# A change to a kernel

A Trainium2 kernel in raw Bass. Each change is traced through the code before it is run; then its result is given, and at the end why.

## The inputs

From the reference program:

~~~python
kernel_name = 'mk_seq_preln_d2_jaxref_r8_08bd29'
~~~

The reference program's inputs, by name, type and shape:

~~~text
L0_attn_x: float32 [4, 512, 128]
L0_attn_w_qkv: float32 [128, 384]
L0_attn_scale: float32 [16, 1, 1]
L0_attn_w_out: float32 [128, 128]
L0_attn_b_out: float32 [128]
L0_ffn_router_w: float32 [128, 16]
L0_ffn_router_b: float32 [16]
L0_ffn_w1: float32 [16, 128, 256]
L0_ffn_b1: float32 [16, 256]
L0_ffn_w2: float32 [16, 256, 128]
L0_ffn_b2: float32 [16, 128]
L1_attn_W_attn: float32 [3072, 128]
L1_attn_b_attn: float32 [3072]
L1_attn_W_proj: float32 [128, 1024]
L1_attn_b_proj: float32 [128]
L1_ffn_w_router: float32 [128, 8]
L1_ffn_w1: float32 [8, 128, 512]
L1_ffn_b1: float32 [8, 512]
L1_ffn_w2: float32 [8, 512, 128]
L1_ffn_b2: float32 [8, 128]
~~~

## The kernel

This version passes the check below. Parts that the changes do not touch are left out, as marked.

~~~python
import math
from contextlib import ExitStack
import numpy as np
import concourse.bass as bass
from concourse import mybir
F32 = mybir.dt.float32
F32R = mybir.dt.float32r
I32 = mybir.dt.int32
BF16 = mybir.dt.bfloat16
U32 = mybir.dt.uint32
ALU = mybir.AluOpType
ACT = mybir.ActivationFunctionType
AX = mybir.AxisListType
P = 128
# ... lines 15 to 22 left out
def apart(eng, passed):
    eng.sem_inc(passed, 1)
def lead(eng, sems):
    for sem in sems:
        eng.sem_inc(sem, LEAD)
class Steps:
    def __init__(self, it, per, before=0, per_trip=None):
# ... lines 30 to 38 left out
def build(nc, a, out):
    B, N, C = a["x"].shape
    NT = N // P
    T = B * NT
# ... lines 43 to 47 left out
    E0, _, I0 = a["w1_0"].shape
    E1 = a["w_all1"].shape[0]
    I1 = (a["w_all1"].shape[2] - 1) * P // (2 * P + 1)
    with ExitStack() as ctx:
# ... lines 52 to 56 left out
        ident = sb("ident", [P, P])
# ... lines 58 to 93 left out
        const_loaded = sem("const_loaded")
        scales_loaded = sem("scales_loaded")
        scales_ready = sem("scales_ready")
        consts = sem("consts")
        passed = sem("passed")
        vacant = sem("vacant")
        SLOTS_L1 = ((T * P - E1) // P + E1) * P
        sorted_x = nc.dram_tensor("sorted_x", [SLOTS_L1, 2 * C + 2], F32)
        shares = nc.dram_tensor("shares", [T * P // 512, E0, 512], F32)
        blank = sb("blank", [P, 2 * C + 2])
        CONST_LOADS = [
            (bo0, a["b_out"].partition_broadcast(P)),
            (bo1, a["b_proj"].partition_broadcast(P)), (bv1, a["b_v"]),
            (rw0, a["router_w"]), (rb0, a["router_b"].partition_broadcast(P)),
            (rw1, a["w_router"]), (b1t0, a["b1_0"]),
        ]
        SCALE_LOADS = [(scale_in, a["scale_rows"]), (rowmask, a["rowmask"]), (bqk_in, a["b_qk"])]
        with nc.Block() as block:
            @block.sync
            def _(sp):
                xd = a["x"].rearrange("b (t p) c -> p (b t) c", p=P)
                for q in range(4):
                    sp.dma_start(x_tok[:, q * T // 4:(q + 1) * T // 4, :],
                                 xd[:, q * T // 4:(q + 1) * T // 4, :]).then_inc(x_loaded, 16)
            @block.scalar
            def _(act):
                for dst, src in SCALE_LOADS:
                    act.dma_start(dst[:], src).then_inc(scales_loaded, 16)
            @block.gpsimd
            def _(pool):
                c = Steps(0, NCONST)
                for t, v in ((ident, 0.0), (strict, 1.0), (ones, 1.0), (notdiag, 1.0), (zero, 0.0),
                             (rneg, -1.0), (causal, 0.0)):
                    c.count(pool.memset(t[:], v).then_inc(consts, 1))
                pool.wait_ge(consts, c.done())
                last = slice(N - P, N)
                def select(t, cmp, fill, base, chan, step):
                    c.count(pool.affine_select(out=t, in_=t, compare_op=cmp, fill=fill, base=base,
                                             pattern=[[step, P]], channel_multiplier=chan).then_inc(consts, 1))
                select(ident[:], ALU.not_equal, 1.0, 0, 1, -1)
                select(strict[:], ALU.is_gt, 0.0, 0, -1, 1)
                select(notdiag[:], ALU.not_equal, 0.0, 0, 1, -1)
                select(rneg[:, last], ALU.is_gt, 0.0, 0, 1, -1)
                select(causal[:, last], ALU.is_ge, -MASKED, 0, 1, -1)
                c.count(pool.memset(blank[:, 0:2 * C + 1], 0.0).then_inc(consts, 1))
# ... lines 139 to 144 stand in the diff
                    return at.enter_context(nc.sbuf_tensor(f"r0_{name}", shape, dt))
                def s_(name):
                    return at.enter_context(nc.semaphore(f"r0_{name}"))
                RW = E0 + 4
                self.st = sbt("st", [P, T, 6])
                self.mv = sbt("mv", [P, T, 2])
                self.ve = sbt("ve", [P, T])
                self.sd = sbt("sd", [P, T])
                self.rs = sbt("rs", [P, T])
                self.power = sbt("power", [P, NT])
                self.xn = sbt("xn", [P, NT, C])
                self.xt = sbt("xt", [P, N])
                self.xt_hi = sbt("xt_hi", [P, T * P], F32R)
                self.xt_lo = sbt("xt_lo", [P, T * P], F32R)
                self.lg = sbt("lg", [P, T, E0])
                self.mx = sbt("mx", [P, T])
                self.pr = sbt("pr", [P, T, RW])
                self.pk = sbt("pk", [P, T, RW])
                self.top = sbt("top", [P, T, 8])
                self.sm = sbt("sm", [P, T])
                self.comb = sbt("comb", [P, B, E0, NT])
                self.comb_t = sbt("comb_t", [E0 * NT, B, P])
                self.share = sbt("share", [P, 2, B, N])
                self.w1s = sbt("w1s", [P, 2, I0])
                self.w2s = sbt("w2s", [P, 2, I0 // P, C])
                self.w1_hi = sbt("w1_hi", [P, 2, I0], F32R)
                self.w1_lo = sbt("w1_lo", [P, 2, I0], F32R)
                self.w2_hi = sbt("w2_hi", [P, 2, I0 // P, C], F32R)
                self.w2_lo = sbt("w2_lo", [P, 2, I0 // P, C], F32R)
                self.step = s_("step")
                self.var_ready = s_("var_ready")
                self.root_ready = s_("root_ready")
                self.root_step = s_("root_step")
                self.xn_ready = s_("xn_ready")
                self.xt_split = s_("xt_split")
                self.shifted = s_("shifted")
                self.router_exp = s_("router_exp")
                self.comb_ready = s_("comb_ready")
                self.comb_stored = s_("comb_stored")
                self.share_in = [s_("share_even"), s_("share_odd")]
                self.weights = [s_("weights_even"), s_("weights_odd")]
                self.w_split = s_("w_split")
                self.steps = 0
            def count(self, ins):
                self.steps += 1
# ... lines 190 to 202 left out
            def act_root(self, act, q):
                _, ts = self.tiles(q)
                act.wait_ge(self.var_ready, q + 1)
                act.activation(self.sd[:, ts], self.ve[:, ts], ACT.Sqrt).then_inc(self.root_ready, 1)
            def pool_root(self, pool, q):
                _, ts = self.tiles(q)
# ... lines 209 to 249 left out
            def dve_logits(self, dve, q, bank):
                _, ts = self.tiles(q)
                return dve.tensor_tensor(self.lg[:, ts, :], bank[:, 0:NT * E0].rearrange("p (t e) -> p t e", e=E0),
                                         rb0[:].unsqueeze(1).to_broadcast([P, NT, E0]), ALU.add)
            def dve_shift(self, dve, q):
                _, ts = self.tiles(q)
# ... lines 256 to 260 left out
            def act_exp(self, act, q):
                _, ts = self.tiles(q)
# ... lines 263 to 275 left out
            def dve_chosen(self, dve, q):
                _, ts = self.tiles(q)
# ... lines 278 to 285 left out
            def dve_shares(self, dve, q):
                _, ts = self.tiles(q)
# ... lines 288 to 305 left out
        def attention0(R):
            UNITS = 4
            PER = H // UNITS
            NU = B * UNITS
            ITEMS = PER * NT
            NS = NU * ITEMS
# ... lines 312 to 344 left out
            NSTEP = NS + 3 * ITEMS
# ... lines 346 to 356 left out
            with ExitStack() as at:
                def sbt(name, shape, dt=F32):
                    return at.enter_context(nc.sbuf_tensor(f"{name}_0", shape, dt))
                def s_(name):
                    return at.enter_context(nc.semaphore(f"{name}_0"))
# ... lines 362 to 389 left out
                s_bank = banks[0:4]
# ... lines 391 to 404 left out
                reduced = s_("reduced")
# ... lines 406 to 422 left out
                def pe_fill(pe, use):
# ... lines 424 to 426 left out
                    if kind == "x":
                        pe.wait_ge(xn_ready, n + 1)
                        for i in range(NT):
                            mm_ = pe.transpose(bank[:, i * P:(i + 1) * P], xn[:, i, :], ident[:])
# ... lines 431 to 441 left out
                    elif kind == "m":
                        pe.wait_ge(m_ready, n + 1)
                        for i in range(NT):
                            mm_ = pe.transpose(bank[:, i * P:(i + 1) * P], mm[:, n % 2, i, :], ident[:])
                    elif kind == "o":
                        pe.wait_ge(o_copied, n + 1)
                        for i in range(NT):
                            mm_ = pe.transpose(bank[:, i * P:(i + 1) * P], o_sb[:, n % 2, i * P:(i + 1) * P], ident[:])
                    elif kind == "y":
                        pe.wait_ge(f_dve, dve_no["o", UNITS * n + UNITS - 1])
                        for i in range(NT):
                            mm_ = pe.transpose(bank[:, i * P:(i + 1) * P], yn[:, n % 2, i, :], ident[:])
                    elif kind == "xr":
                        pe.wait_ge(R.xn_ready, n + 1)
                        for i in range(NT):
                            mm_ = pe.transpose(bank[:, i * P:(i + 1) * P], R.xn[:, i, :], ident[:])
# ... lines 458 to 463 left out
                    elif kind == "ct":
                        pe.wait_ge(R.comb_ready, n + 1)
                        mm_ = pe.transpose(bank[0:E0 * NT, 0:P], R.comb[:, n, :, :].rearrange("p e t -> p (e t)"), ident[:])
# ... lines 467 to 472 left out
                def pe_mask(pe, a):
# ... lines 474 to 478 left out
                    if a >= 4:
                        pe.wait_ge(reduced, a // 2 - 1)
                    pe.matmul(s_bank[a % 4][:, K - P:K], ident_b[:], (pen_rest if i else pen_top)[:], start=True,
                              stop=False, skip_group_check=True)
                def pe_score(pe, a):
                    U, j = divmod(a, ITEMS)
                    i, g = divmod(j, PER)
                    K = P * (i + 1)
                    rows = slice(32 * g, 32 * g + 32)
                    pe.matmul(s_bank[a % 4][:, 0:K], q1[rows, U % 2, i * P:K], kst[rows, U % 3, 0:K], start=False, stop=True,
                              skip_group_check=True).then_inc(scored, 1)
                def pe_shift(pe, c):
                    U, j = divmod(c, ITEMS)
                    kb, g = divmod(j, PER)
                    W = N - P * kb
                    rows = slice(32 * g, 32 * g + 32)
                    if j == 0:
                        pe.wait_ge(f_dve, dve_no["m", U])
                    if c >= 2:
                        pe.wait_ge(exped, c // 2)
                    pe.matmul(e_bank[c % 2][:, 0:W], kst[rows, U % 3, kb * P:(kb + 1) * P], q2[rows, U % 2, kb * P:N],
                              start=True, stop=True).then_inc(shifted, 1)
                def pe_pv(pe, r):
                    U, kb = divmod(r, NT)
                    b, u = divmod(U, UNITS)
                    pe.wait_ge(cleared, r + 1)
                    if kb == 0:
                        pe.wait_ge(f_act, act_no["v", b])
                        if U >= 1:
                            pe.wait_ge(o_copied, U)
                    for g in range(PER):
                        mm_ = pe.matmul(o_bank[32 * g:32 * g + VW, kb * P:N], v_aug[:, b % 2, kb, PER * u + g, :],
                                        pT[:, (PER * r + g) % PR, 0:N - kb * P], start=(kb == 0), stop=(kb == NT - 1),
                                        skip_group_check=True)
                    mm_.then_inc(pv_done, 1)
                def pe_program(pe):
                    pe.wait_ge(w_loaded[0], 64)
                    pe.wait_ge(preset, PRESETS)
                    for use in FIRST:
                        pe_fill(pe, use)
                    for s0 in range(0, NSTEP, 2):
                        both = (s0, s0 + 1)
                        for s in both:
                            if s < NS:
                                pe_mask(pe, s)
                        for s in both:
                            if s < NS:
# ... lines 526 to 531 stand in the diff
                            for use in fills_at(s):
                                pe_fill(pe, use)
                def dve_stats(dve, c, tiles):
                    t = slice(tiles[0], tiles[-1] + 1)
                    for i in tiles:
                        c.count(dve.bn_stats(st[:, i, :], x_tok[:, i, :]).then_inc(dve_step, 1))
                    dve.wait_ge(dve_step, c.done())
                    for i in tiles:
                        c.count(dve.bn_aggr(mv[:, i, :], st[:, i, :]).then_inc(dve_step, 1))
                    dve.wait_ge(dve_step, c.done())
                    dve.tensor_scalar(ve[:, t], mv[:, t, 1], EPS, None, ALU.add).then_inc(var_ready, 1)
                def dve_invert_root(dve, c, part, t, done=None):
                    dve.wait_ge(root_ready, part + 1)
                    c.count(dve.reciprocal(rs[:, t], sd[:, t]).then_inc(dve_step, 1))
                    dve.wait_ge(dve_step, c.done())
                    if done:
                        dve.sem_inc(done, 1)
                def dve_norm(dve):
                    for i in range(NT):
                        ins = dve.tensor_scalar(xn[:, i, :], x_tok[:, i, :], mv[:, i, 0:1], rs[:, i:i + 1],
                                                ALU.subtract, ALU.mult)
                    ins.then_inc(xn_ready, 1)
                def dve_drain(dve, use):
                    kind, n = use
                    bank = f_bank
                    if kind in ("q", "k"):
                        dve.wait_ge(f_act, act_no[use])
                    else:
                        dve.wait_ge(filled, fill_no[use] + 1)
                    if kind == "q":
                        if n >= 2:
                            dve.wait_ge(f_dve, dve_no["m", n - 2])
                        ins = dve.scalar_tensor_tensor(out=q1[:, n % 2, :], in0=bank[:],
                                                       scalar=bq[:, n % UNITS:n % UNITS + 1],
                                                       in1=high[:, 0, :].bitcast(F32), op0=ALU.mult, op1=ALU.add)
                    elif kind == "k":
                        if n >= 3:
                            dve.wait_ge(shifted, ITEMS * (n - 2))
                        ins = dve.scalar_tensor_tensor(out=kst[:, n % 3, :], in0=bank[:], scalar=rowmask[:, 4:5],
                                                       in1=high[:, 1, :].bitcast(F32), op0=ALU.mult, op1=ALU.add)
                    elif kind == "m":
                        if n >= 2:
                            dve.wait_ge(shifted, ITEMS * (n - 1))
                        ins = dve.tensor_tensor(q2[:, n % 2, :], bank[:], q1[:, n % 2, :].bitcast(F32), ALU.add)
                    elif kind == "o":
# ... lines 577 to 618 left out
                def dve_max(dve, a):
# ... lines 620 to 625 left out
                    dve.tensor_reduce(top[:, U % 2, i, g:g + 2], psum[:, a % 4:a % 4 + 2, 0:K], AX.X, ALU.max).then_inc(reduced, 1)
                def dve_program(dve):
# ... lines 628 to 641 left out
                    for s in range(NSTEP + 1):
# ... lines 643 to 645 left out
                        if s < NS and s % 2 == 0:
# ... lines 647 to 696 left out
                def act_program(act):
# ... lines 698 to 703 left out
                    for s in range(NSTEP + 1):
# ... lines 705 to 707 left out
                        if LAG <= s < NS + LAG and s % 2 == 0:
# ... lines 709 to 722 left out
                def pool_presets(pool):
                    pool.tensor_copy(ident_b[:], ident[:]).then_inc(preset, 1)
# ... lines 725 to 755 left out
                def pool_rows(pool, U):
                    rows = mm[:, U % 2, :, :].rearrange("p i (g w) -> p i g w", w=32)
                    pool.wait_ge(reduced, ITEMS // 2 * (U + 1))
# ... lines 759 to 807 left out
                with nc.Block() as block:
                    @block.sync
                    def _(sp):
# ... lines 811 to 822 left out
                    def _(pe):
                        pe_program(pe)
                    @block.vector
                    def _(dve):
                        dve_program(dve)
                    @block.scalar
                    def _(act):
                        act_program(act)
                    @block.gpsimd
                    def _(pool):
                        pool_program(pool)
        def attention1():
# ... lines 835 to 837 left out
            NS = B * SLOTS1
# ... lines 839 to 893 left out
            NSTEP = NS + OUT_AFTER
# ... lines 895 to 900 left out
            with ExitStack() as at:
                def sbt(name, shape, dt=F32):
                    return at.enter_context(nc.sbuf_tensor(f"{name}_1", shape, dt))
                def s_(name):
                    return at.enter_context(nc.semaphore(f"{name}_1"))
# ... lines 906 to 927 left out
                s_bank = banks[0:2]
# ... lines 929 to 970 left out
                def pe_fill(pe, use):
# ... lines 972 to 974 left out
                    if kind == "x":
                        pe.wait_ge(xn_ready, b + 1)
                        for i in range(NT):
                            mm = pe.transpose(bank[:, i * P:(i + 1) * P], xn[:, i, :], ident[:])
# ... lines 979 to 1001 left out
                    elif kind == "dec":
# ... lines 1003 to 1006 left out
                        if j:
                            pe.matmul(bank[:, 0:P * j], strict[:], rl[:, o:o + P * j], start=True, stop=False,
                                      skip_group_check=True)
                        for r in range(j):
                            mm = pe.matmul(bank[:, 0:P * (r + 1)], ones[:], rl[:, OFF[r]:OFF[r] + P * (r + 1)],
                                           start=False, stop=(r == j - 1), skip_group_check=True)
# ... lines 1013 to 1015 left out
                                           start=(ch == 0), stop=(ch == PAIRS - 1))
                    else:
                        t = b
                        pe.wait_ge(o_copied, 2 * t + 2)
                        for ch in range(PAIRS):
                            mm = pe.matmul(bank[:, 0:P], yt[:, t % 2, ch, :], wo[:, ch, :],
                                           start=(ch == 0), stop=(ch == PAIRS - 1))
                    mm.then_inc(filled, 1)
                def pe_score(pe, n):
                    b, i, p = place(n)
                    K = P * (i + 1)
                    if n:
                        pe.wait_ge(biased, 2 * n)
                    pe.wait_ge(f_act, act_no["k", b, p])
                    for h in range(2):
                        rows = slice(64 * h, 64 * h + 64)
                        pe.matmul(s_bank[h][:, 0:K], q_sb[rows, b % 2, p, i * P:K], k_sb[rows, b % 2, p, 0:K],
                                  start=True, stop=True).then_inc(scored, 1)
                def pe_turn(pe, n):
                    _, i, _ = place(n)
                    for h in range(2):
                        pe.wait_ge(normed, 2 * n + h + 1)
                        if n:
                            pe.wait_ge(pt_ready, 2 * (n - 1) + h + 1)
                        for kb in range(i + 1):
                            mm = pe.transpose(t_bank[h][:, kb * P:(kb + 1) * P],
                                              probs[:, (2 * n + h) % PR, kb * P:(kb + 1) * P], ident[:])
                        mm.then_inc(turned, 1)
                def pe_pv(pe, n):
                    b, i, p = place(n)
                    pe.wait_ge(pt_ready, 2 * n + 2)
                    if p == 0:
                        pe.wait_ge(f_act, act_no["v", b, 2 * i + 1])
                    if n % 4 == 0 and n >= 8:
                        pe.wait_ge(o_copied, n // 4 - 1)
                    bank = o_bank[n // 4 % 2]
                    cols = slice(p % 4 * P, p % 4 * P + P)
                    for kb in range(i + 1):
                        for h in range(2):
                            c = (2 * p + h) * D1
                            mm = pe.matmul(bank[64 * h:64 * h + 64, cols], v_sb[:, b % 2, kb, c:c + D1],
                                           pt[:, (2 * n + h) % 4, kb * P:(kb + 1) * P],
                                           start=(kb == 0), stop=(kb == i), skip_group_check=True)
                    mm.then_inc(pv_done, 1)
# ... lines 1060 to 1067 stand in the diff
                        if TURN_LAG <= n < NS + TURN_LAG:
                            pe_turn(pe, n - TURN_LAG)
                        if PV_LAG <= n < NS + PV_LAG:
                            pe_pv(pe, n - PV_LAG)
                        for use in fills_at(n):
                            pe_fill(pe, use)
                def dve_stats(dve, c, tiles):
                    t = slice(tiles[0], tiles[-1] + 1)
                    for i in tiles:
                        c.count(dve.bn_stats(st[:, i, :], x_tok[:, i, :]).then_inc(dve_step, 1))
                    dve.wait_ge(dve_step, c.done())
                    for i in tiles:
                        c.count(dve.bn_aggr(mv[:, i, :], st[:, i, :]).then_inc(dve_step, 1))
                    dve.wait_ge(dve_step, c.done())
                    dve.tensor_scalar(ve[:, t], mv[:, t, 1], EPS, None, ALU.add).then_inc(var_ready, 1)
                def dve_invert_root(dve, c, part, t):
                    dve.wait_ge(root_ready, part + 1)
                    c.count(dve.reciprocal(rs[:, t], sd[:, t]).then_inc(dve_step, 1))
                    dve.wait_ge(dve_step, c.done())
                def dve_norm(dve, b):
                    if b:
                        dve.wait_ge(filled, fill_no["x", b - 1, 0] + 1)
                    for i in range(NT):
                        t = b * NT + i
                        ins = dve.tensor_scalar(xn[:, i, :], x_tok[:, t, :], mv[:, t, 0:1], rs[:, t:t + 1],
                                                ALU.subtract, ALU.mult)
                    ins.then_inc(xn_ready, 1)
                def dve_split_x(dve, use):
                    dve.wait_ge(f_act, act_no[use])
                    dve.tensor_tensor(xb_lo[:], fill_bank(use)[:], xb_hi[:].bitcast(F32),
                                      ALU.subtract).then_inc(x_split, 1)
                def dve_drain(dve, use):
                    kind, b, j = use
                    bank = fill_bank(use)
                    dve.wait_ge(filled, fill_no[use] + 1)
                    if kind == "bv":
                        ins = dve.tensor_tensor(bo1[:], bo1[:], bank[:, 0:P], ALU.add)
                    elif kind == "rs":
                        K = P * (j + 1)
                        ins = dve.scalar_tensor_tensor(out=rl[:, OFF[j]:OFF[j] + K], in0=bank[:, 0:K], scalar=0.0,
                                                       in1=rneg[:, N - K:N], op0=ALU.min, op1=ALU.mult)
                    elif kind == "dec":
                        K = P * (j + 1)
                        if b:
# ... lines 1112 to 1122 left out
                for n in range(NS - 1, -1, -1):
# ... lines 1124 to 1144 left out
                def dve_bias(dve, n, h):
# ... lines 1146 to 1153 left out
                    dve.tensor_tensor_reduce(probs[:, k, 0:K], s_bank[h][:, 0:K], adj[:, OFF[i]:OFF[i] + K], 1.0,
# ... lines 1155 to 1159 left out
                def dve_program(dve):
# ... lines 1161 to 1179 left out
                    for n in range(NSTEP + 1):
# ... lines 1181 to 1185 left out
                        if n < NS:
                            dve_bias(dve, n, 0)
                        if 1 <= n <= NS:
                            dve_invert(dve, n - 1)
                        if n < NS:
# ... lines 1191 to 1193 left out
                        if n < NS:
# ... lines 1195 to 1216 left out
                def act_exp(act, n, h):
                    _, i, _ = place(n)
# ... lines 1219 to 1223 left out
                def act_copy(act, n, h):
                    _, i, _ = place(n)
# ... lines 1226 to 1236 left out
                def act_program(act):
# ... lines 1238 to 1243 left out
                    for n in range(NSTEP + 1):
# ... lines 1245 to 1247 left out
                        if TURN_LAG <= n < NS + TURN_LAG:
# ... lines 1249 to 1251 left out
                        if m >= 0 and m % 4 == 0 and m // 4 < NS // 4:
                            act_out(act, m // 4)
                        if n < NS:
# ... lines 1255 to 1274 left out
                def pool_norm(pool, n):
                    _, i, _ = place(n)
# ... lines 1277 to 1288 left out
                def pool_program(pool):
# ... lines 1290 to 1292 left out
                    for n in range(NS):
# ... lines 1294 to 1304 left out
                with nc.Block() as block:
                    @block.tensor
                    def _(pe):
                        pe_program(pe)
                    @block.vector
                    def _(dve):
                        dve_program(dve)
                    @block.scalar
                    def _(act):
                        act_program(act)
                    @block.gpsimd
                    def _(pool):
                        pool_program(pool)
        def experts0(R):
            E, I, TOPK = E0, I0, 4
# ... lines 1320 to 1327 left out
            with ExitStack() as at:
                def sbt(name, shape, dt=F32):
                    return at.enter_context(nc.sbuf_tensor(f"m0_{name}", shape, dt))
                def s_(name):
                    return at.enter_context(nc.semaphore(f"m0_{name}"))
# ... lines 1333 to 1353 left out
                h_bank = banks[0:4]
# ... lines 1355 to 1362 left out
                def pe_first(pe, t, m):
# ... lines 1364 to 1369 left out
                    for f in range(NF):
                        pe.wait_ge(hid_full, LEAD + n * NF + f - 3)
                        bank = h_bank[(s * NF + f) % 4]
# ... lines 1373 to 1377 left out
                def pe_second(pe, t, m):
# ... lines 1379 to 1385 left out
                    for f in range(NF):
                        pe.matmul(o_bank[k][:], R.w2_hi[:, u, f, :], hid_hi[:, s, f, :], start=first and f == 0,
                                  stop=False, skip_group_check=True)
                        pe.matmul(o_bank[k][:], R.w2_lo[:, u, f, :], hid_hi[:, s, f, :], start=False, stop=False,
                                  skip_group_check=True)
                        mm = pe.matmul(o_bank[k][:], R.w2_hi[:, u, f, :], hid_lo[:, s, f, :], start=False,
                                       stop=last and f == NF - 1, skip_group_check=True)
                    mm.then_inc(expert_out, 1)
                def pe_turn_last(pe):
                    pe.wait_ge(R.xn_ready, CH)
                    for i in range(TC):
                        mm = pe.transpose(o_bank[LAST][:, i * P:(i + 1) * P], R.xn[:, i, :], ident[:])
# ... lines 1398 to 1404 left out
                def pe_comb_last(pe):
                    pe.wait_ge(R.comb_ready, CH)
                    pe.wait_ge(biased, 1)
                    pe.transpose(o_bank[LAST][0:E * TC, 0:P], R.comb[:, LAST, :, :].rearrange("p e t -> p (e t)"),
                                 ident[:]).then_inc(comb_turned, 1)
                def pe_bias(pe, k):
                    if k == 0:
                        pe.wait_ge(comb_back, 32)
                    pe.matmul(o_bank[k][:], b2_e[:], comb_e[:, k, :], start=False, stop=False, skip_group_check=True)
                def pe_back(pe, k):
# ... lines 1415 to 1417 left out
                    for i in range(TC):
                        cols = slice(i * P, (i + 1) * P)
                        mm = pe.transpose(h_bank[k][:, cols], y[:, k, cols], ident[:])
# ... lines 1421 to 1472 left out
                def dve_back(dve, k):
                    dve.wait_ge(y_back, k + 1)
                    xs = x_tok[:, k * TC:(k + 1) * TC, :]
                    dve.tensor_tensor(xs, xs, h_bank[k][:].rearrange("p (i c) -> p i c", c=C), ALU.add)
# ... lines 1477 to 1498 left out
                def act_hidden(act, t, m):
                    n, e, u, k, s = unit(t, m)
                    for f in range(NF):
# ... lines 1502 to 1505 left out
                        act.activation(hid[:, s, f, :], h_bank[(s * NF + f) % 4][:], ACT.Gelu,
# ... lines 1507 to 1542 left out
                DONE = [max(n for n, (e, _, _) in enumerate(OPENING) if e == u) + 1 for u in range(2)]
# ... lines 1544 to 1580 left out
                with nc.Block() as block:
                    @block.sync
                    def _(sp):
                        sp_program(sp)
                    @block.tensor
                    def _(pe):
                        pe_program(pe)
                    @block.vector
                    def _(dve):
                        dve_program(dve)
                    @block.scalar
                    def _(act):
                        act_program(act)
                    @block.gpsimd
                    def _(pool):
                        pool_program(pool)
        def experts1():
            E, I, NF = E1, I1, I1 // P
# ... lines 1599 to 1612 left out
            with ExitStack() as at:
                def sbt(name, shape, dt=F32):
                    return at.enter_context(nc.sbuf_tensor(f"s_{name}", shape, dt))
                def s_(name):
                    return at.enter_context(nc.semaphore(f"s_{name}"))
# ... lines 1618 to 1626 left out
                mx = sbt("mx", [P, T])
                pr = sbt("pr", [P, T, RW])
                pk = sbt("pk", [P, T, RW])
                top = sbt("top", [P, T, 8])
                sm = sbt("sm", [P, T])
                sel = sbt("sel", [P, T, E])
                comb = sbt("comb", [P, T, E])
                ca = sbt("ca", [P, LEADT + T, E])
                cb = sbt("cb", [P, LEADT + T, E])
                steps_of = sbt("steps_of", [P, LEVELS])
                blk_no = sbt("blk_no", [P, NBLK])
                full = sbt("full", [P, E, LEVELS])
                ea = sbt("ea", [P, LEADT + E])
                eb = sbt("eb", [P, LEADT + E])
                pos = sbt("pos", [P, T, E])
                destf = sbt("destf", [P, T])
                dest = sbt("dest", [P, T], U32)
                before_b = sbt("before_b", [P, NBLK, E])
                tabf = sbt("tabf", [P, NBLK])
                table = sbt("table", [P, NBLK], I32)
                wb = sbt("wb", [P, WD, ROW])
                xg = sbt("xg", [P, NBLK, G, W])
                x_t = sbt("x_t", [P, 2, BLK])
                hid = sbt("hid", [P, 2, NF, BLK])
                y = sbt("y", [P, 2, BLK])
                xo = sbt("xo", [P, OD, G, C])
                h_bank = banks[0:4]
                o_bank = banks[4:6]
                turn_bank = banks[6]
                back_bank = banks[7]
                norm_step = s_("norm_step")
                var_ready = s_("var_ready")
                root_ready = s_("root_ready")
                xn_ready = s_("xn_ready")
                xnt_ready = s_("xnt_ready")
                xt_ready = s_("xt_ready")
                xt_used = s_("xt_used")
                shifted = s_("shifted")
                router_exp = s_("router_exp")
                router_step = s_("router_step")
                chosen = s_("chosen")
                prefixes = s_("prefixes")
                consts1 = s_("consts")
                weighted = s_("weighted")
                x_packed = s_("x_packed")
# ... lines 1672 to 1677 stand in the diff
                x_ready = s_("x_ready")
                hidden = s_("hidden")
                hid_ready = s_("hid_ready")
                expert_out = s_("expert_out")
                y_ready = s_("y_ready")
                y_back = s_("y_back")
                summed = s_("summed")
                put = [s_(f"put{k}") for k in range(OD)]
                def pe_first(pe, b):
                    pe.wait_ge(weights[b % WD], 16 * (b // WD + 1))
                    pe.wait_ge(x_ready, b + 1)
                    if b >= 2:
                        pe.wait_ge(hid_ready, NF * (b - 1))
                    for f in range(NF):
                        cols = slice(f * P, (f + 1) * P)
                        half = slice(f % 2 * BLK, (f % 2 + 1) * BLK)
                        mm = pe.matmul(h_bank[2 * (b % 2) + f // 2][:, half], wb[:, b % WD, cols], x_t[:, b % 2, :],
                                       start=True, stop=True)
                        if f % 2:
                            mm.then_inc(hidden, 1)
                def pe_turn(pe, b):
                    pe.wait_ge(fetched[b], 16)
                    if b:
                        pe.wait_ge(x_ready, b)
                    for g in range(G):
                        mm = pe.transpose(turn_bank[:, g * P:(g + 1) * P], xg[:, b, g, C:2 * C], ident[:])
                    mm.then_inc(turned, 1)
                def pe_second(pe, b):
                    u = b % 2
                    if b >= 2:
                        pe.wait_ge(y_ready, b - 1)
                    dst = o_bank[u][:, 0:BLK]
                    for f in range(NF):
                        pe.wait_ge(hid_ready, b * NF + f + 1)
                        cols = slice(I + f * P, I + (f + 1) * P)
                        mm = pe.matmul(dst, wb[:, b % WD, cols], hid[:, u, f, :], start=(f == 0), stop=(f == NF - 1))
                    mm.then_inc(expert_out, 1)
                def pe_back(pe, b):
                    pe.wait_ge(y_ready, b + 1)
                    if b:
                        pe.wait_ge(summed, b)
                    for g in range(G):
                        cols = slice(g * P, (g + 1) * P)
                        mm = pe.transpose(back_bank[:, cols], y[:, b % 2, cols], ident[:])
                    mm.then_inc(y_back, 1)
                def pe_program(pe):
                    for q in range(CH + 1):
                        if q < CH:
                            pe.wait_ge(xn_ready, q + 1)
                            if q >= 2:
                                pe.wait_ge(xt_ready, q - 1)
                            for i in range(TC):
                                mm = pe.transpose(banks[6 + q % 2][:, i * P:(i + 1) * P], pay[:, q * TC + i, C:2 * C],
                                                  ident[:])
                            mm.then_inc(xnt_ready, 1)
                        if q >= 1:
                            pe.wait_ge(xt_ready, q)
                            for i in range(TC):
                                t = (q - 1) * TC + i
                                mm = pe.matmul(banks[5][:, t * E:(t + 1) * E], xt[:, (q - 1) % 2, i * P:(i + 1) * P],
                                               rw1[:], start=True, stop=True)
                            mm.then_inc(xt_used, 1)
                    pe.wait_ge(chosen, 1)
# ... lines 1741 to 1746 stand in the diff
                            pe_first(pe, b)
                        if b + 1 < NBLK:
                            pe_turn(pe, b + 1)
                        if 1 <= b <= NBLK:
                            pe_second(pe, b - 1)
                        if b >= 2:
                            pe_back(pe, b - 2)
                def dve_stats(dve, c, q):
                    tiles = range(q * TC, (q + 1) * TC)
                    for t in tiles:
                        c.count(dve.bn_stats(st[:, t, :], x_tok[:, t, :]).then_inc(norm_step, 1))
                    dve.wait_ge(norm_step, c.done())
                    for t in tiles:
                        c.count(dve.bn_aggr(mv[:, t, :], st[:, t, :]).then_inc(norm_step, 1))
                    dve.wait_ge(norm_step, c.done())
                    ts = slice(tiles[0], tiles[-1] + 1)
                    dve.tensor_scalar(ve[:, ts], mv[:, ts, 1], EPS, None, ALU.add).then_inc(var_ready, 1)
                def dve_norm(dve, c, q):
                    tiles = range(q * TC, (q + 1) * TC)
                    ts = slice(tiles[0], tiles[-1] + 1)
                    dve.wait_ge(root_ready, q + 1)
                    c.count(dve.reciprocal(rs[:, ts], sd[:, ts]).then_inc(norm_step, 1))
                    dve.wait_ge(norm_step, c.done())
                    for t in tiles:
                        ins = dve.tensor_scalar(pay[:, t, C:2 * C], x_tok[:, t, :], mv[:, t, 0:1], rs[:, t:t + 1],
                                                ALU.subtract, ALU.mult)
                    ins.then_inc(xn_ready, 1)
                def dve_route(dve):
                    R = Steps(0, 9 + 2 * T)
                    dve.wait_ge(xt_used, CH)
                    lp = banks[5][:, 0:T * E].rearrange("p (t e) -> p t e", e=E)
                    R.count(dve.tensor_copy(lg[:], lp).then_inc(router_step, 1))
                    R.count(dve.memset(pr[:, :, E:RW], 2.0).then_inc(router_step, 1))
                    dve.wait_ge(router_step, R.done())
                    R.count(dve.tensor_reduce(mx[:], lg[:], AX.X, ALU.max).then_inc(router_step, 1))
                    dve.wait_ge(router_step, R.done())
                    dve.tensor_tensor(lg[:], lg[:], mx[:].unsqueeze(2).to_broadcast([P, T, E]),
                                      ALU.subtract).then_inc(shifted, 1)
                    dve.wait_ge(router_exp, 1)
                    R.count(dve.tensor_reduce(sm[:], pr[:, :, 0:E], AX.X, ALU.add).then_inc(router_step, 1))
                    dve.wait_ge(router_step, R.done())
                    R.count(dve.reciprocal(mx[:], sm[:]).then_inc(router_step, 1))
                    dve.wait_ge(router_step, R.done())
                    R.count(dve.tensor_tensor(pr[:, :, 0:E], pr[:, :, 0:E], mx[:].unsqueeze(2).to_broadcast([P, T, E]),
# ... lines 1791 to 1889 left out
                def act_hidden(act, b):
# ... lines 1891 to 1893 left out
                    for f in range(NF):
                        half = slice(f % 2 * BLK, (f % 2 + 1) * BLK)
                        act.wait_ge(hidden, b * NF // 2 + f // 2 + 1)
                        act.activation(hid[:, u, f, :], h_bank[2 * u + f // 2][:, half], ACT.Relu,
# ... lines 1898 to 1901 left out
                        act.wait_ge(y_back, b - 1)
                    act.activation(y[:, b % 2, :], o_bank[b % 2][:, 0:BLK], ACT.Identity,
                                   bias=wb[:, b % WD, ROW - 1:ROW]).then_inc(y_ready, 1)
                def act_program(act):
                    for q in range(CH + 2):
                        if q < CH:
                            ts = slice(q * TC, (q + 1) * TC)
                            act.wait_ge(var_ready, q + 1)
                            act.activation(sd[:, ts], ve[:, ts], ACT.Sqrt).then_inc(root_ready, 1)
                        if q >= 2:
                            p = q - 2
                            act.wait_ge(xnt_ready, p + 1)
                            if p >= 2:
                                act.wait_ge(xt_used, p - 1)
                            act.activation(xt[:, p % 2, :], banks[6 + p % 2][:], ACT.Copy).then_inc(xt_ready, 1)
                    act.wait_ge(shifted, 1)
                    act.activation(pr[:, :, 0:E], lg[:], ACT.Exp).then_inc(router_exp, 1)
                    for b in range(NBLK + 1):
                        if b < NBLK:
                            act_hidden(act, b)
                        if b >= 1:
                            act_out(act, b - 1)
                def pool_put(pool, b):
                    pool.wait_ge(summed, b + 1)
                    for g in range(G):
                        where = xg[:, b, g, 2 * C + 1:2 * C + 2].bitcast(U32)
                        pool.indirect_dma_start(out_rows, bass.IndirectOffsetOnAxis(where, 0), xo[:, b % OD, g, :], None,
                                                bounds_check=T * P - 1, oob_is_err=False).then_inc(put[b % OD], 16)
                def pool_program(pool):
                    pool.iota(ids[:], [[P, T]], base=0, channel_multiplier=1).then_inc(consts1, 1)
                    for j in range(LEVELS):
                        pool.memset(steps_of[:, j:j + 1], float(BLK * j)).then_inc(consts1, 1)
                    pool.iota(blk_no[:], [[1, NBLK]], base=0, channel_multiplier=0,
                              allow_small_or_imprecise_dtypes=True).then_inc(consts1, 1)
                    pool.wait_ge(consts1, 1)
                    pool.tensor_copy(pay[:, :, 2 * C + 1].bitcast(I32), ids[:]).then_inc(consts1, 1)
                    for q in range(CH):
                        ts = slice(q * TC, (q + 1) * TC)
                        pool.tensor_copy(pay[:, ts, 0:C], x_tok[:, ts, :]).then_inc(x_packed, 1)
                    pool.wait_ge(xn_ready, CH)
                    pool.wait_ge(x_packed, CH)
                    pool.wait_ge(weighted, 1)
                    pool.wait_ge(consts1, LEVELS + 3)
                    pool.wait_ge(vacant, 16)
                    pool.wait_ge(dest_ready, 1)
# ... lines 1947 to 1952 stand in the diff
                    sp.wait_ge(table_ready, 1)
                    for b in range(WD):
                        sp_weights(sp, b)
                    sp.wait_ge(scattered, 16 * T)
                    for b in range(NBLK):
                        sp_fetch(sp, b)
                    for b in range(WD, NBLK):
                        sp_weights(sp, b)
                    for k in range(OD):
                        uses = len(range(k, NBLK, OD))
                        sp.wait_ge(put[k], 16 * G * uses)
                def sp_weights(sp, b):
                    if b >= WD:
                        sp.wait_ge(y_ready, b - WD + 1)
                    e = sp.value_load(table[0:1, b:b + 1], min_val=0, max_val=E - 1)
                    sp.dma_start(wb[:, b % WD, :],
                                 a["w_all1"][bass.ds(e, 1)].rearrange("e p i -> p (e i)")).then_inc(weights[b % WD], 16)
                def sp_fetch(sp, b):
                    rows = sorted_x[b * BLK:(b + 1) * BLK, :].rearrange("(g p) w -> p g w", p=P)
                    sp.dma_start(xg[:, b], rows).then_inc(fetched[b], 16)
                with nc.Block() as block:
                    @block.sync
                    def _(sp):
                        sp_program(sp)
                    @block.tensor
                    def _(pe):
                        pe_program(pe)
                    @block.vector
                    def _(dve):
                        dve_program(dve)
                    @block.scalar
                    def _(act):
                        act_program(act)
                    @block.gpsimd
                    def _(pool):
                        pool_program(pool)
        with ExitStack() as across:
            R = Routing(across)
            attention0(R)
            experts0(R)
        attention1()
        experts1()
def kernel(**inputs):
    import concourse.bacc as bacc
    from concourse.bass_utils import run_bass_kernel_spmd
# ... lines 1998 to 2028 left out
    E, _, F = i["L0_ffn_w1"].shape
# ... lines 2030 to 2033 left out
    E, _, F = i["L1_ffn_w1"].shape
# ... lines 2035 to 2045 left out
~~~

## The check

Each version is built for the chip and then run in the instruction-level simulator with its race detector on. The run must end, and the outputs must be finite and agree with the reference within bounds. A version can fail by a data race, a semaphore race, a deadlock, NaN or inf, wrong values, a read of memory that it has not written, or a refusal by the build. The simulator fills memory that was never written with NaN and refuses most reads of bytes that still belong to an earlier tile.

## Change 1, to the kernel above

~~~diff
--- before.py
+++ after.py
@@ -139,6 +139,9 @@
                 c.count(pool.memset(blank[:, 2 * C + 1:].bitcast(I32), NOWHERE).then_inc(consts, 1))
                 pool.wait_ge(consts, c.done())
                 c.close()
+        def pe_warm(pe, bank, n):
+            for _ in range(n):
+                pe.matmul(bank[:, 0:P], ident[:], ident[:], start=True, stop=True, skip_group_check=True)
         class Routing:
             def __init__(self, at):
                 def sbt(name, shape, dt=F32):
@@ -526,6 +529,10 @@
                                 pe_score(pe, s)
                             if LAG <= s < NS + LAG:
                                 pe_shift(pe, s - LAG)
+                        if s0 == NS + 2:
+                            pe.wait_ge(reduced, NS // 2 - 1)
+                        if s0 >= NS + 2:
+                            pe_warm(pe, s_bank[0], 2)
                         for s in both:
                             if s >= PV_LAG and (s - PV_LAG) % NT == 0 and s - PV_LAG < NS:
                                 pe_pv(pe, (s - PV_LAG) // NT)
@@ -1060,8 +1067,10 @@
                 def pe_program(pe):
                     pe.wait_ge(w_loaded[1], 64)
                     pe.wait_ge(w1_split, 12)
+                    pe_warm(pe, s_bank[0], 14)
                     for use in FIRST:
                         pe_fill(pe, use)
+                        pe_warm(pe, s_bank[0], {("x", 0, 0): 12, ("k", 0, 0): 3}.get(use, 0))
                     for n in range(NSTEP):
                         if n < NS:
                             pe_score(pe, n)
@@ -1672,6 +1681,7 @@
                 dest_ready = s_("dest_ready")
                 table_ready = s_("table_ready")
                 scattered = s_("scattered")
+                nearly = s_("nearly_scattered")
                 weights = [s_(f"weights{k}") for k in range(WD)]
                 fetched = [s_(f"fetched{k}") for k in range(NBLK)]
                 turned = s_("turned")
@@ -1741,6 +1751,8 @@
                     flat = sel[:].rearrange("p t e -> p (t e)")
                     pe.matmul(banks[4][:, 0:T * E], strict[:], flat, start=True, stop=True)
                     pe.matmul(banks[3][:, 0:T * E], ones[:], flat, start=True, stop=True).then_inc(prefixes, 1)
+                    pe.wait_ge(nearly, 1)
+                    pe_warm(pe, h_bank[0], 20)
                     pe_turn(pe, 0)
                     for b in range(NBLK + 2):
                         if b < NBLK:
@@ -1947,6 +1959,8 @@
                     for t in range(T):
                         pool.indirect_dma_start(sorted_x[:, :], bass.IndirectOffsetOnAxis(dest[:, t:t + 1], 0),
                                                 pay[:, t, :], None).then_inc(scattered, 16)
+                        if t == T - 4:
+                            pool.sem_inc(nearly, 1)
                     for b in range(NBLK):
                         pool_put(pool, b)
                 def sp_program(sp):
~~~

### Trace

1. The hunks in order.
 - A helper `pe_warm(pe, bank, n)` issues n matmuls, `ident` against `ident`, into `bank[:, 0:P]` with `start=True, stop=True` and no increment.
 - attention0: a wait on `reduced` at `s0 == NS + 2`, then two warm matmuls into `s_bank[0]` (banks[0]) on that and every later trip.
 - attention1: 14 warm matmuls into `s_bank[0]` before the first fill, 12 after fill `("x", 0, 0)`, 3 after `("k", 0, 0)`.
 - experts1: a new semaphore `nearly`.
 - experts1, PE: `wait_ge(nearly, 1)` and 20 warm matmuls into `h_bank[0]` (banks[0]) before `pe_turn(pe, 0)`.
 - experts1, Pool: `sem_inc(nearly, 1)` after the scatter `t == T - 4`.

2. The helper's operands. `ident` is `sb("ident", [P, P])`, used already as the fp32 third operand of every transpose. Pool writes it by memset and `affine_select`, then waits `consts` before the first block ends. Output is 128 fp32 columns, 512 bytes of a 2 KiB bank. The Trainium skill limits a matmul output to one PSUM bank and 512 fp32 columns, so this is legal. Stationary and moving operands start at partition 0, and the output starts there too.

3. Does `start=True` in bank 0 damage an open accumulation group? The skill's PSUM page says that a first matmul clears the bits of its own bank only, in the quadrants written. In attention0 the open group across trips is `o_bank` in `pe_pv`, a different bank from `s_bank = banks[0:4]`, since `pe_pv` must keep partial sums while the scores cycle over all four. The score group `pe_mask` then `pe_score` exists only for `s < NS`. At `s0 >= NS + 2` neither is issued, so no group in bank 0 is open.

4. Who reads bank 0 at `s0 = NS + 2`? `dve_max` reads `psum[:, a % 4:a % 4 + 2, 0:K]` and adds 1 to `reduced` per even a. `NS = NU * ITEMS = B * 4 * PER * NT`, a multiple of 4. Pair a=0 reads banks 0,1 and makes the count 1; a=2 reads 2,3 and makes 2; a middle pair a=4k reads 0,1 and makes 2k+1. Pair a=NS-4 reads banks 0,1 and makes NS/2-1. Pair a=NS-2 reads banks 2,3 and makes NS/2.

5. Is the threshold `NS // 2 - 1` one too low? It admits the warm matmuls when pair NS-4 has completed, while pair NS-2 may still be reading. That pair has `a % 4 == 2`, so it touches banks 2 and 3 only. `pe_mask` uses the same arithmetic: at a it waits for `a // 2 - 1`, and putting a = NS gives precisely NS//2-1. The increments come from the DVE reductions themselves, so each fires on completion. The last read of bank 0 is ordered before the first warm write.

6. Do later trips need the wait again? From NS+4 to NSTEP-2 no score is written to bank 0, so no further reduction reads it. The printed `dve_drain` reads `f_bank`; ACT's `exped` pass belongs to `e_bank`. The lines that fix these banks are left out, but four score banks, two `e_bank`, one `f_bank` and one `o_bank` make the eight. One wait serves all later trips.

7. Can the wait close a cycle? The loop has `s0` even and `NSTEP = NS + 3 * ITEMS`, so s0 reaches NS+2. DVE's maximum for pair NS-4 belongs to its step NS-4 (`if s < NS and s % 2 == 0`). The PE work that DVE waits for up to there, directly or through ACT and Pool, is of steps at most about NS-4, all issued before s0=NS+2. The `pe_pv` calls delayed by the wait come later than anything that reduction needs. The wait is met.

8. Row tiles. `pe_score` writes bank 0 from 32-row tiles, and the skill warns that different row tiles writing one bank at once collide. The last such writes to bank 0 are those of a=NS-4, whose result DVE has already reduced when the warm matmuls start. That is stronger than queue order.

9. End of attention0 into experts0. Warm matmuls carry no increment. experts0 uses `h_bank = banks[0:4]`, first written by PE again; the skill says matmuls complete in program order, so ACT's read behind a later matmul's increment is also behind the warm writes. DVE writes none of banks 0 to 3 in the printed lines.

10. attention1 start. Could experts0 readers still hold banks[0]? `dve_back` and the Gelu activation read `h_bank` in the preceding `nc.Block()`. The phases are separated by the block's end. Banks[0] is idle.

11. Warm matmuls between fills. After fill x of batch 0 ACT and DVE may be draining `fill_bank(use)`. Is that ever `s_bank[0]`? The definition is left out. The printed banks are two `s_bank`, two `t_bank`, two `o_bank`, leaving two for fills; nothing printed puts a fill in an `s_bank`, and `pe_score(0)` writes `s_bank[0]` without waiting for a fill there to be drained, other than through `f_act` of k. The `.get(use, 0)` handles other uses, and the fill's own increment was already attached inside `pe_fill`.

12. The first score. `pe_score(pe, 0)` has no `biased` wait at n=0 and writes `s_bank[0][:, 0:128]` with `start=True`, after `wait_ge(f_act, ...)`. It overwrites the identity values. `dve_bias` reads columns 0:K with K=128 only behind `scored`, which comes from this later PE instruction. For n≥1 wider K is written in full by each score. No identity value reaches a result.

13. experts1. Before the new lines PE writes banks 6, 7, 5, 4 and 3. Banks[0] is not read in the printed lines before `hidden`. `pe_first(pe, 0)` then writes h_bank[0] halves 0 and 1 with `start=True`, f=0 and f=1, replacing the warm columns in PE order. `pe_turn(0)` goes to banks[6].

14. `nearly`: one increment, one waiter with threshold 1, so no second increment can meet it. T is at least 4 because `shares` has `T * P // 512` rows, so t=T-4 occurs once. Pool gets there through `dest_ready`, `weighted`, `xn_ready`, `vacant`; the PE inputs to those (`prefixes`, `xt_used`) are issued before the wait. Before the change PE's next wait was `fetched[0]`, needing `scattered` at 16*T and so all of Pool's scatters; the new wait is weaker. It guards no data: `ident` is all the warm matmuls read. The real data order stays with `fetched[b]`.

15. One more semaphore: the total cannot be formed since NBLK is left out, and growth is one. The name `s_nearly_scattered` is distinct.

16. Weighing. The riskiest new access is the warm write to bank 0 at s0=NS+2 beside DVE's last reductions, and `pe.wait_ge(reduced, NS // 2 - 1)` with NS divisible by 4 closes it. The residual doubt is the omitted `fill_bank`. The forecast is a pass.

Verdict before the run: it passes the check (chance of passing: 92 in 100).

### Result

The version passed the check. It also gave the right result on a Trainium2 chip.

## Why change 1 passed

A near version failed with a semaphore race:

~~~text
SemaphoreRace: PE (I-13491) waits for semaphore $201 s_scattered >= 176, which can be met by Pool (I-14638) (incremented it to 16), Pool (I-14641) (incremented it to 32), Pool (I-14644) (incremented it to 48), Pool (I-14647) (incremented it to 64), Pool (I-14650) (incremented it to 80), Pool (I-14653) (incremented it to 96), Pool (I-14656) (incremented it to 112), Pool (I-14659) (incremented it to 128), Pool (I-14662) (incremented it to 144), Pool (I-14665) (incremented it to 160), Pool (I-14668) (incremented it to 176) and also by Pool (I-14653) (incremented it to 96), Pool (I-14656) (incremented it to 112), Pool (I-14659) (incremented it to 128), Pool (I-14662) (incremented it to 144), Poo [cut]
~~~

From that version to this one:

~~~diff
--- before.py
+++ after.py
@@ -1682,4 +1682,5 @@
                 table_ready = s_("table_ready")
                 scattered = s_("scattered")
+                nearly = s_("nearly_scattered")
                 weights = [s_(f"weights{k}") for k in range(WD)]
                 fetched = [s_(f"fetched{k}") for k in range(NBLK)]
@@ -1751,5 +1752,5 @@
                     pe.matmul(banks[4][:, 0:T * E], strict[:], flat, start=True, stop=True)
                     pe.matmul(banks[3][:, 0:T * E], ones[:], flat, start=True, stop=True).then_inc(prefixes, 1)
-                    pe.wait_ge(scattered, 16 * (T - 5))
+                    pe.wait_ge(nearly, 1)
                     pe_warm(pe, h_bank[0], 20)
                     pe_turn(pe, 0)
@@ -1959,4 +1960,6 @@
                         pool.indirect_dma_start(sorted_x[:, :], bass.IndirectOffsetOnAxis(dest[:, t:t + 1], 0),
                                                 pay[:, t, :], None).then_inc(scattered, 16)
+                        if t == T - 4:
+                            pool.sem_inc(nearly, 1)
                     for b in range(NBLK):
                         pool_put(pool, b)
~~~

The easiest place to break was the new PE wait in experts1. The near version had PE wait with `pe.wait_ge(scattered, 16 * (T - 5))`. The message gives 176, so T is 16. Each of the 16 scatters adds 16 to the same semaphore and no line makes one finish before the next is issued, so 176 can be reached by different sets of increments. The message lists such sets: one beginning with the first scatter and ending at 176, another beginning with the increment to 96. The Trainium skill's DMA page says why a partial count on a shared semaphore names no particular transfer.

Here PE waits with `pe.wait_ge(nearly, 1)`, and Pool's `pool.sem_inc(nearly, 1)` runs once, at t = 12. One increment and one wait leave nothing ambiguous. It marks that 13 scatters were issued, not that they landed, which is enough: the warm matmuls read only `ident`. Scattered rows are still guarded by `sp.wait_ge(scattered, 16 * T)`, a full total of 256, and then by `fetched[b]`.

The other exposed place is bank 0 in attention0. Pair NS-4 is its last reader and brings `reduced` to NS/2-1, exactly the count waited for; pair NS-2 reads banks 2 and 3.

The trace in hindsight. The forecast was right. Step 14 decided it: one increment, one waiter, no data guarded. It did not set out why a partial wait on `scattered` would have raced. Its bound of T at least 4 is loose but true; the message makes T 16. Steps 4 and 5 recount correctly. Steps 3, 6 and 11 rest on left-out bank assignments (`o_bank`, `e_bank`, `f_bank`, `fill_bank`), and step 10 on the left-out head of `pe_fill` and on the block's end separating phases. The pass settles those doubts for the checker, and the right result on the chip agrees with it.

To carry over. When a change makes an engine wait for part of a series of DMAs sharing one semaphore, check whether different sets of increments can meet the count. If the wait only sets timing, check that its own semaphore has one increment, or that each increment the wait does not count is ordered after the wait or after the increments it counts, and that the real data still wait for a count that cannot be met without their transfers, such as the full total.
